# Sorted-token expert gated block followed by normalised FFN with routed LoRA experts

A Trainium2 kernel in raw Bass, and a series of changes to it. Each change is traced through the code, then its result is given.

Pool gathers token rows into `xg` as 19 items of 128 rows: 16 tiles plus three extras for tiles that an expert boundary cuts. In the item loop the vector engine takes statistics and normalises, Pool forms `rstd`, the tensor engine multiplies by the item's expert weights, the scalar engine applies Silu and makes the high halves of split operands, and `add_product` adds the gated result into `xg`. The tile phase normalises each tile again into `h2`, splits it into fp16 halves that SP transposes by DMA, multiplies by the FFN weights, routes over LoRA experts with a softmax and top two, and adds the scaled sum into `out`, for the last two tiles by way of `xg`. `stats`, `rstd`, `centre` and `h2` are single buffers reused by every tile. Counting semaphores such as `stats2_ready`, `rstd2_ready`, `h2_ready` and `h2_lo_ready` order their readers and writers, on one engine as well as across engines.

## The inputs

The reference program's inputs, by name, type and shape:

~~~text
x: float32 [4, 512, 512]
itok_BxS_13_99985: int32 [4, 512]
ctx_2048: float32 [4, 512, 512]
g_xattn: float32 [1]
g_ffn: float32 [1]
L0_ffn_W_base: float32 [512, 512]
L0_ffn_b_base: float32 [512]
L0_ffn_A_s: float32 [512, 16]
L0_ffn_B_s: float32 [16, 512]
L0_ffn_A_r: float32 [6, 512, 16]
L0_ffn_B_r: float32 [6, 16, 512]
L0_ffn_W_router: float32 [512, 6]
L0_ffn_b_router: float32 [6]
~~~

## The kernel

This version passes the check below. Parts that the changes do not touch are left out, as marked.

~~~python
from contextlib import ExitStack
import concourse.bass as bass
from concourse import mybir
ALU = mybir.AluOpType
ACT = mybir.ActivationFunctionType
AX = mybir.AxisListType
F32 = mybir.dt.float32
F32R = mybir.dt.float32r
F16 = mybir.dt.float16
BF16 = mybir.dt.bfloat16
I32 = mybir.dt.int32
P = 128
VOCAB = 25000
EPS = 1e-5
TOP_K = 2
WARM_UP = 29
WARM_BETWEEN = 5
EXTRA_AT = 8
def build_block(nc, x, ids, ct, gates, w_ffn, w_up, b_router, out):
    N, D = x.shape
    S = ct.shape[0]
    KC = D // P
    TILES = N // P
    EXTRAS = S - 1
    ITEMS = TILES + EXTRAS
    TPP = N // P
    PER_EXPERT = VOCAB // S
    E = b_router.shape[0]
    LORA = w_up.shape[0] - 1
    R = LORA // (E + 1)
    WN = w_ffn.shape[1]
    NA = (WN // 2 + 1) // 2 * 2
    NB = WN - NA
    BB = D - NA
    HR = BB + LORA
    assert NA <= 512 and NB <= 512 and LORA + 1 <= P and ITEMS == 19 and TILES == 16
    def tile_position(t):
        return t if t < EXTRA_AT else t + EXTRAS
    with ExitStack() as ctx:
        def sb(name, shape, dt=F32):
            return ctx.enter_context(nc.sbuf_tensor(name, shape, dt))
        def bank(name):
            return ctx.enter_context(nc.psum_tensor(name, [P, 512], F32))
        def sem(name):
            return ctx.enter_context(nc.semaphore(name))
        xg = sb("xg", [P, ITEMS * D])
        ct_split = sb("ct_split", [P, S * KC * 2 * D], F32R)
        ct_stage = sb("ct_stage", [P, S, KC, D])
        w_split = sb("w_split", [P, KC * 2 * WN], F16)
        up_split = sb("up_split", [LORA + 1, 2, D], F32R)
        w_stage = ct_stage[:, 0:2].rearrange("p s k n -> p (s k n)")[:, 0:KC * WN]
        up_stage = ct_stage[0:LORA + 1, 2, 0, :]
        h = sb("h", [P, D])
        scaled = [sb(f"scaled{turn}", [P, D]) for turn in range(3)]
        h2 = sb("h2", [P, D])
        centre = sb("centre", [P, 1])
        hT = sb("hT", [P, 2, D], F32R)
        silu = sb("silu", [P, D])
        act = sb("act", [P, D])
        actT = sb("actT", [P, 2, D], F32R)
        hT_1 = sb("hT_1", [P, 2, D], F32R)
        hTs = (hT, hT_1)
        h_split = [sb(f"h_split{slot}", [P, 2 * D], F16) for slot in range(2)]
        hT_half = [sb(f"hT_half{slot}", [P, 2 * KC, P], F16) for slot in range(2)]
        h2_split = [sb(f"h2_split{turn}", [P, 2 * D], F16) for turn in range(3)]
        h2T = [sb(f"h2T{turn}", [P, 2 * KC, P], F16) for turn in range(3)]
        hw = sb("hw", [P, LORA + 1])
        hwT = sb("hwT", [LORA + 1, 2, P], F32R)
        bn = sb("bn", [P, 6])
        stats = sb("stats", [P, 2])
        rstd = sb("rstd", [P, 1])
        var_eps = sb("var_eps", [P, 1])
        minus_half = sb("minus_half", [P, 1])
        gathered_mark = sb("gathered_mark", [P, 1])
        w_squares = sb("w_squares", [P, 1])
# ... lines 76 to 97 left out
        slot_tile = sb("slot_tile", [P, TPP], I32)
        tile_starts = sb("tile_starts", [P, TILES - 1])
        begun = sb("begun", [P, EXTRAS, TILES - 1])
        item_tile = sb("item_tile", [P, ITEMS])
        in_item = sb("in_item", [P, TPP, ITEMS])
# ... lines 103 to 178 left out
        LATE_KEY = S - 1
        DVE_ONEHOTS = TPP - 5
        def ct_half(s, half):
            ks = slice(half * KC // 2, (half + 1) * KC // 2)
            split = ct_split[:, s * KC * 2 * D:(s + 1) * KC * 2 * D].rearrange(
                "p (k h n) -> p k h n", k=KC, h=2)
            return ct_stage[:, s, ks], split[:, ks, 0, :], split[:, ks, 1, :]
        CONSTS = 13
        SUMMED = TILES - 2
        def target_done(t):
            return EXTRA_AT + EXTRAS if t < EXTRA_AT else t + EXTRAS + 1
        H2_POWER = 10
        H_POWER = 10
        DMA_FROM = 3
        W_LOAD_AT = 3
        W_SQUARE_AT = W_LOAD_AT + KC + 1
        W_SCALE_AT = W_SQUARE_AT + 1
        W_SPLIT_AT = W_SCALE_AT + 1
        W_TOP = 14
        S_TOTAL, S_INVERSE, S_W = 0, 1, 2
        def scale_of(which):
            return w_scale[:, which:which + 1].bitcast(F32)
        def cols(tensor, position, width=D):
            return tensor[:, bass.ds(position * width, width)]
        @block.sync
        def _(sp):
# ... lines 205 to 214 left out
            for l in range(TILES):
                sp.wait_ge(h2_lo_ready, l + 1)
                sp.dma_start_transpose(h2T[l % 3][:], h2_split[l % 3][:]).then_inc(h2T_landed[l % 3], 16)
            sp.wait_ge(x2_stored, 16 * SUMMED)
            for turn in range(3):
                sp.wait_ge(added[turn], 16 * len(range(turn, SUMMED, 3)))
            sp.wait_ge(out_stored, 16 * (TILES - SUMMED))
        @block.gpsimd
        def _(pool):
            nc.gpsimd.memset(before[:], 1.0).then_inc(pool_step, 1)
            nc.gpsimd.memset(scan_keep[:], 1.0).then_inc(pool_step, 1)
            nc.gpsimd.iota(iota_row[:], [[1, P]], base=0, channel_multiplier=0,
                           allow_small_or_imprecise_dtypes=True).then_inc(consts_ready, 1)
# ... lines 228 to 238 left out
            nc.gpsimd.iota(extra_key[:], [[1, EXTRAS]], base=1, channel_multiplier=0,
                           allow_small_or_imprecise_dtypes=True).then_inc(consts_ready, 1)
            nc.gpsimd.memset(ident[:], 0.0).then_inc(pool_step, 1)
            nc.gpsimd.memset(pair_least[:], 0.0).then_inc(pool_step, 1)
            pool.wait_ge(pool_step, 2)
            nc.gpsimd.affine_select(out=before[:], in_=before[:], compare_op=ALU.is_gt, fill=0.0,
                                    base=0, pattern=[[1, P]], channel_multiplier=-1
                                    ).then_inc(consts_ready, 1)
            keep = scan_keep[:].rearrange("p (s c) -> p s c", c=TPP)
            nc.gpsimd.affine_select(out=keep, in_=keep, compare_op=ALU.is_gt, fill=0.0, base=0,
                                    pattern=[[0, S], [1, TPP]], channel_multiplier=0
                                    ).then_inc(consts_ready, 1)
            pool.wait_ge(pool_step, 4)
            nc.gpsimd.affine_select(out=ident[:], in_=ident[:], compare_op=ALU.not_equal, fill=1.0,
                                    base=0, pattern=[[-1, P]], channel_multiplier=1
                                    ).then_inc(consts_ready, 1)
            nc.gpsimd.affine_select(out=pair_least[:], in_=pair_least[:], compare_op=ALU.is_ge,
                                    fill=-1.5e-38, base=0, pattern=[[-1, E], [1, E]],
                                    channel_multiplier=0).then_inc(consts_ready, 1)
            nc.gpsimd.memset(minus_half[:], -0.5).then_inc(consts_ready, 1)
            nc.gpsimd.memset(ones_f32[:], 1.0).then_inc(consts_ready, 1)
            pool.wait_ge(consts_ready, CONSTS)
            def root(n, done, step, divisor=1.0):
                nc.gpsimd.tensor_scalar(var_eps[:], stats[:, 1:2], EPS, divisor, ALU.add, ALU.mult
                                        ).then_inc(pool_step, 1)
                pool.wait_ge(pool_step, step)
                nc.gpsimd.tensor_tensor(rstd[:], var_eps[:], minus_half[:], ALU.pow).then_inc(done, 1)
                pool.wait_ge(done, n + 1)
            AHEAD = 4
            def gather(q):
                nc.gpsimd.indirect_dma_start(
                    cols(xg, q), None, x, bass.IndirectOffsetOnAxis(row_index[:, q:q + 1], 0)
                ).then_inc(x_landed[q], 16)
            def ct_lo(half):
                pool.wait_ge(ct_hi_ready, 2 * (S - 1) + half + 1)
                stage, hi, lo = ct_half(S - 1, half)
                if half:
                    pool.wait_ge(ct_lo_ready, S - 1)
                ins = nc.gpsimd.tensor_tensor(lo, stage, hi.bitcast(F32), ALU.subtract)
                if half:
                    ins.then_inc(ct_lo_ready, 1)
            pool.wait_ge(slot_lo_ready, 1)
            for c in range(DVE_ONEHOTS, TPP):
                nc.gpsimd.tensor_scalar(lo_onehot[:, c, :], iota_row[:], slot_lo[:, c:c + 1], None,
                                        ALU.is_equal).then_inc(pool_onehots_ready, 1)
            pool.wait_ge(rows_ready, 1)
            gather(0)
            gather(1)
            nc.gpsimd.memset(gathered_mark[:], 0.0).then_inc(first_gathered, 1)
            for q in range(2, AHEAD):
                gather(q)
            def store_x2(t):
                pool.wait_ge(x2_ready, target_done(t))
                q = tile_position(t)
                nc.gpsimd.indirect_dma_start(
                    out, bass.IndirectOffsetOnAxis(row_index[:, q:q + 1], 0), cols(xg, q), None
                ).then_inc(x2_stored, 16)
            next_gather, next_store = AHEAD, 0
            for n in range(ITEMS):
                pool.wait_ge(stats_ready, n + 1)
                root(n, rstd_ready, 4 + n + 1, 1.0 if n < DMA_FROM else 2.0 ** (-2 * H_POWER))
                if n == 1:
                    ct_lo(0)
                    ct_lo(1)
                else:
                    for q in range(next_gather, min(ITEMS, next_gather + (2 if n >= DMA_FROM else 1))):
                        gather(q)
                        next_gather = q + 1
                for t in range(next_store, min(SUMMED, next_store + 3)):
                    if target_done(t) <= n - 4:
                        store_x2(t)
                        next_store = t + 1
            def centred_root(n, step):
                nc.gpsimd.tensor_scalar(var_eps[:], stats[:, 1:2], EPS, 2.0 ** (-2 * H2_POWER), ALU.add, ALU.mult
                                        ).then_inc(pool_step, 1)
                pool.wait_ge(pool_step, step)
                if n:
                    pool.wait_ge(h2_ready, n)
                nc.gpsimd.tensor_tensor(rstd[:], var_eps[:], minus_half[:], ALU.pow).then_inc(pool_step, 1)
                pool.wait_ge(pool_step, step + 1)
                nc.gpsimd.tensor_scalar(centre[:], stats[:, 0:1], -1.0, rstd[:], ALU.mult, ALU.mult
                                        ).then_inc(rstd2_ready, 1)
                pool.wait_ge(rstd2_ready, n + 1)
            def tile_root(n):
                pool.wait_ge(stats2_ready, n + 1)
                centred_root(n, 4 + ITEMS + 2 * n + 1)
            def add_scaled(t):
                pool.wait_ge(scaled_ready, 2 * (t + 1))
                q = tile_position(t)
                nc.gpsimd.indirect_dma_start(
                    out, bass.IndirectOffsetOnAxis(row_index[:, q:q + 1], 0), scaled[t % 3][:], None,
                    compute_op=ALU.add).then_inc(added[t % 3], 16)
            tile_root(0)
            for n in (1, 2, 3):
                for t in range(next_store, min(SUMMED, next_store + 2)):
                    store_x2(t)
                    next_store = t + 1
                tile_root(n)
            for t in range(next_store, SUMMED):
                store_x2(t)
            for n in range(4, TILES + 3):
                if n < TILES:
                    tile_root(n)
                if n == 5:
                    pool.wait_ge(x2_stored, 16 * SUMMED)
                if 0 <= n - 5 < SUMMED:
                    add_scaled(n - 5)
            for t in range(SUMMED, TILES):
                pool.wait_ge(last_rows_ready, 2 * (t - SUMMED + 1))
                q = tile_position(t)
                nc.gpsimd.indirect_dma_start(
                    out, bass.IndirectOffsetOnAxis(row_index[:, q:q + 1], 0), cols(xg, q), None
                ).then_inc(out_stored, 16)
        @block.scalar
        def _(act_e):
            act_e.wait_ge(gates_loaded, 16)
            nc.scalar.activation(gates_t[:], gates_raw[:], ACT.Tanh).then_inc(gates_ready, 1)
            nc.scalar.preload_act_table(ACT.Silu)
            def ct_hi(s, half):
                act_e.wait_ge(ct_loaded[s], 16)
                stage, hi, lo = ct_half(s, half)
                nc.scalar.activation(hi, stage, ACT.Copy).then_inc(ct_hi_ready, 1)
            def w_hi(k):
                nc.scalar.activation(w_split[:, bass.ds(k * 2 * WN, WN)], cols(w_stage, k, WN), ACT.Copy,
                                     scale=scale_of(S_W)).then_inc(w_hi_ready, 1)
            def hT_hi(q, to=hT):
                act_e.wait_ge(hT_done, q + 1)
                nc.scalar.activation(to[:, 0], hT_ps[:], ACT.Copy).then_inc(hT_hi_ready, 1)
            def silu_of(q, bank=z_ps):
                act_e.wait_ge(z_done, q + 1)
                nc.scalar.activation(silu[:], bank[:], ACT.Silu).then_inc(silu_ready, 1)
            def actT_hi(q):
                act_e.wait_ge(actT_done, q + 1)
                nc.scalar.activation(actT[:, 0], actT_ps[:], ACT.Copy).then_inc(actT_hi_ready, 1)
            def landings_of(q):
                return len(range(q % 2 if q % 2 >= DMA_FROM else DMA_FROM + (q - DMA_FROM) % 2, q + 1, 2))
            def h_hi(q):
                act_e.wait_ge(h_ready, q + 1)
                if q >= DMA_FROM + 2:
                    act_e.wait_ge(hT_landed[q % 2], 16 * landings_of(q - 2))
                nc.scalar.activation(h_split[q % 2][:, 0:D], h[:], ACT.Copy).then_inc(h_hi_ready, 1)
            def widen(q):
                act_e.wait_ge(hT_landed[q % 2], 16 * landings_of(q))
                nc.scalar.activation(hTs[q % 2][:].rearrange("p a n -> p (a n)"),
                                     hT_half[q % 2][:].rearrange("p b t -> p (b t)"), ACT.Copy,
                                     scale=2.0 ** -H_POWER).then_inc(hT_ready, 1)
            def load_w(k):
                act_e.dma_start(cols(w_stage, k, WN), w_ffn[k * P:(k + 1) * P, :]).then_inc(w_loaded[k], 16)
            def h2_norm(l):
                act_e.wait_ge(rstd2_ready, l + 1)
                if l:
                    act_e.wait_ge(h2_lo_ready, l)
                nc.scalar.activation(h2[:], cols(xg, tile_position(l)), ACT.Identity, bias=centre[:], scale=rstd[:]
                                     ).then_inc(h2_ready, 1)
            def h2_hi(l):
                act_e.wait_ge(h2_ready, l + 1)
                nc.scalar.activation(h2_split[l % 3][:, 0:D], h2[:], ACT.Copy).then_inc(h2_hi_ready, 1)
            def expo(l):
                act_e.wait_ge(max_ready, l + 1)
                nc.scalar.activation(expd[:], logits[:], ACT.Exp, bias=neg_max[:],
                                     accum_out=exp_sum[:]).then_inc(exp_ready, 1)
            def hwT_hi(l):
                act_e.wait_ge(hwT_done, l + 1)
                nc.scalar.activation(hwT[:, 0], hwT_ps[0:LORA + 1, 0:P], ACT.Copy).then_inc(hwT_hi_ready, 1)
            def scale_a(t):
                act_e.wait_ge(up_done, t + 1)
                if t >= 3:
                    act_e.wait_ge(added[t % 3], 16 * (t // 3))
                nc.scalar.activation(scaled[t % 3][:, 0:NA], ffn_a[t % 3][:, 0:NA], ACT.Copy, scale=up_gate[:]
                                     ).then_inc(scaled_ready, 1)
            def scale_b(t):
                nc.scalar.activation(scaled[t % 3][:, NA:D], ffn_b[t % 3][:, 0:BB], ACT.Copy, scale=up_gate[:]
                                     ).then_inc(scaled_ready, 1)
            for s in range(LATE_KEY):
# ... lines 413 to 415 left out
            ct_hi(LATE_KEY, 0)
            ct_hi(LATE_KEY, 1)
            hT_hi(1, to=hT_1)
            silu_of(0)
            actT_hi(0)
            silu_of(1, z_1_ps)
            hT_hi(2)
            actT_hi(1)
            h_hi(3)
            h_hi(4)
            silu_of(2)
            widen(3)
            actT_hi(2)
            for q in range(3, ITEMS):
                if q + 2 < ITEMS:
                    h_hi(q + 2)
                if q + 1 < ITEMS:
                    widen(q + 1)
                if q >= ITEMS - 2:
                    h2_norm(q - ITEMS + 2)
                silu_of(q)
                if q == ITEMS - 1:
                    nc.scalar.preload_act_table(ACT.Exp)
                if q >= ITEMS - 2:
                    h2_hi(q - ITEMS + 2)
                if q == W_SQUARE_AT:
                    for k in range(KC):
                        act_e.wait_ge(w_loaded[k], 16)
                    nc.scalar.activation(w_split[:].bitcast(BF16)[:, 0:KC * WN], w_stage, ACT.Square,
                                         accum_out=w_squares[:]).then_inc(w_squared, 1)
                if W_SPLIT_AT <= q < W_SPLIT_AT + KC:
                    if q == W_SPLIT_AT:
                        act_e.wait_ge(w_scale_ready, 1)
                    w_hi(q - W_SPLIT_AT)
                if q == W_SPLIT_AT + KC:
                    act_e.wait_ge(up_loaded, 16)
                    nc.scalar.activation(up_split[:, 0], up_stage, ACT.Copy).then_inc(w_hi_ready, 1)
                actT_hi(q)
                if W_LOAD_AT <= q < W_LOAD_AT + KC:
                    if q == W_LOAD_AT:
                        act_e.wait_ge(ct_lo_ready, 3)
                    load_w(q - W_LOAD_AT)
                if q == W_LOAD_AT + KC:
                    act_e.dma_start(up_stage, w_up).then_inc(up_loaded, 16)
            h2_norm(2)
            h2_hi(2)
            for l in range(1, TILES):
                expo(l - 1)
                if l + 2 < TILES:
                    h2_norm(l + 2)
                    h2_hi(l + 2)
                if l >= 2:
                    scale_a(l - 2)
                    scale_b(l - 2)
                hwT_hi(l - 1)
            expo(TILES - 1)
            hwT_hi(TILES - 1)
        @block.tensor
        def _(pe):
            pe.wait_ge(consts_ready, CONSTS)
            pe.wait_ge(totals_ready, 1)
            nc.tensor.matmul(sort_ps[:, 0:S], before[:], totals[:], start=True, stop=False)
            nc.tensor.matmul(sort_ps[:, 0:S], ones[:], totals_before[:], start=False, stop=True)
            nc.tensor.matmul(sort_ps[:, S:2 * S], ones[:], totals_before[:], start=True, stop=True
                             ).then_inc(bases_done, 1)
            for c in range(TPP):
                if c < DVE_ONEHOTS:
                    pe.wait_ge(perm_in_ready, c + 1)
# ... lines 484 to 488 left out
            def keep_warm(count):
                for c in range(count):
                    nc.tensor.matmul(warm_ps[:], before[:],
                                     lo_onehot[:, 0:KC, :].rearrange("p a b -> p (a b)"), start=True, stop=True)
            keep_warm(WARM_UP)
            def hi_passes(ps, lhs, rhs, k):
                at = slice(k * P, (k + 1) * P)
                for part in (0, 1):
                    nc.tensor.matmul(ps, lhs[:, 0, at], rhs(part), start=(k == 0 and part == 0), stop=False)
            def lo_pass(ps, lhs, rhs, k):
                at = slice(k * P, (k + 1) * P)
                return nc.tensor.matmul(ps, lhs[:, 1, at], rhs(0), start=False, stop=(k == KC - 1))
            def ffn_hi_passes(ps, turn, rhs, k):
                for part in (0, 1):
                    nc.tensor.matmul(ps, h2T[turn][:, k], rhs(part), start=(k == 0 and part == 0), stop=False)
            def ffn_lo_pass(ps, turn, rhs, k):
                return nc.tensor.matmul(ps, h2T[turn][:, KC + k], rhs(0), start=False, stop=(k == KC - 1))
            def transpose_chunks(ps, src):
                for k in range(KC):
                    at = slice(k * P, (k + 1) * P)
                    last = nc.tensor.transpose(ps[:, at], src[:, at], ident[:])
                return last
            def expert_weights(key, k):
                return lambda part: ct_split[:, bass.ds(((key * KC + k) * 2 + part) * D, D)]
            def expert_hi(ps, lhs, key):
                for k in range(KC):
                    hi_passes(ps[:], lhs, expert_weights(key, k), k)
            def expert_lo(ps, lhs, key):
                for k in range(KC):
                    last = lo_pass(ps[:], lhs, expert_weights(key, k), k)
                return last
            def key_of(q):
                return pe.value_load(key_table[0:1, bass.ds(q, 1)], min_val=0, max_val=S - 1)
            def transpose_h(q):
                pe.wait_ge(h_ready, q + 1)
                transpose_chunks(hT_ps, h).then_inc(hT_done, 1)
            def product_z(q, slot):
                key = key_of(q)
                pe.wait_ge(hT_ready, q - DMA_FROM + 1)
                expert_hi(z_ps, hTs[slot], key)
                expert_lo(z_ps, hTs[slot], key).then_inc(z_done, 1)
            def product_y(q, key=None, bank_used=True, between=None):
                if key is None:
                    key = key_of(q)
                if bank_used:
                    pe.wait_ge(x2_ready, q)
                pe.wait_ge(actT_hi_ready, q + 1)
                expert_hi(y_ps, actT, key)
                if between is not None:
                    between()
                pe.wait_ge(actT_lo_ready, q + 1)
                expert_lo(y_ps, actT, key).then_inc(y_done, 1)
            def transpose_act(q):
                pe.wait_ge(act_ready, q + 1)
                transpose_chunks(actT_ps, act).then_inc(actT_done, 1)
            def w_cols(k, part, lo_col, hi_col):
                at = (k * 2 + part) * WN
                return w_split[:, at + lo_col:at + hi_col]
            def ffn_bank(turn, which):
                lo_col, hi_col = ((0, NA), (NA, WN))[which]
                ps = (ffn_a, ffn_b)[which][turn][:, 0:hi_col - lo_col]
                return ps, lambda k: lambda part: w_cols(k, part, lo_col, hi_col)
            BANK_A, BANK_B = 0, 1
            def ffn_hi(turn, k, banks=(BANK_A, BANK_B)):
                for which in banks:
                    ps, weights_of = ffn_bank(turn, which)
                    ffn_hi_passes(ps, turn, weights_of(k), k)
            def ffn_lo(turn, banks=(BANK_A, BANK_B), ks=range(KC)):
                for k in ks:
                    for which in banks:
                        ps, weights_of = ffn_bank(turn, which)
                        last = ffn_lo_pass(ps, turn, weights_of(k), k)
                return last
            def transpose_hw(l):
                pe.wait_ge(hw_ready, l + 1)
                nc.tensor.transpose(hwT_ps[0:LORA + 1, 0:P], hw[:], ident[:]).then_inc(hwT_done, 1)
# ... lines 565 to 604 left out
            def item(q, slot):
                product_z(q, slot)
                product_y(q - 1)
                transpose_act(q)
# ... lines 609 to 626 left out
            def tile(l, turn, landing, bank_used=True):
                if bank_used:
                    pe.wait_ge(scaled_ready, 2 * (l - 2))
                pe.wait_ge(h2T_landed[turn], 16 * landing)
                for k in range(KC):
                    ffn_hi(turn, k)
                transpose_hw(l - 1)
                ffn_lo(turn).then_inc(ffn_done, 1)
                product_up(l - 1, (turn + 2) % 3)
            tile(1, 1, 1, bank_used=False)
            pe.wait_ge(x2_ready, ITEMS)
            tile(2, 2, 1, bank_used=False)
            with pe.Fori(1, TILES // 3) as turns:
# ... lines 640 to 658 left out
        def _(dve):
            steps = [0]
            def after(ins, *meanwhile):
                steps[0] += 1
                ins.then_inc(dve_step, 1)
                dve.wait_ge(dve_step, steps[0])
# ... lines 665 to 671 left out
            def ct_lo(s, half):
                dve.wait_ge(ct_hi_ready, 2 * s + half + 1)
                stage, hi, lo = ct_half(s, half)
                ins = tt(lo, stage, hi.bitcast(F32), ALU.subtract)
                if half:
                    ins.then_inc(ct_lo_ready, 1)
            def reach(slots):
                return tt(reached[:], slots[:].unsqueeze(2).to_broadcast([P, ITEMS, S - 1]),
                          sort_ps[:, S + 1:2 * S].unsqueeze(1).to_broadcast([P, ITEMS, S - 1]), ALU.is_ge)
            def count_reached(keys):
                return nc.vector.tensor_reduce(keys[:], reached[:], axis=AX.X, op=ALU.add)
# ... lines 683 to 692 left out
            nc.vector.tensor_tensor_scan(
                totals_before[:, 1:S], scan_ones[:, 1:S], rank[:, 0:S - 1, TPP - 1], 0.0,
                ALU.mult, ALU.add).then_inc(totals_ready, 1)
            dve.wait_ge(bases_done, 1)
            after(tt(begun[:], sort_ps[:, S + 1:2 * S].unsqueeze(2).to_broadcast([P, EXTRAS, TILES - 1]),
# ... lines 698 to 704 left out
            after(ts(slot[:], slot1[:], -1.0, None, ALU.add),
                  reach(first_slot))
            ts(slot_lo[:], slot[:], P - 1, None, ALU.bitwise_and).then_inc(slot_lo_ready, 1)
            after(ts(slot_tile[:], slot[:], P.bit_length() - 1, None, ALU.logical_shift_right),
                  tt(target_table[:], item_tile[:], past_extras[:], ALU.add))
# ... lines 710 to 726 left out
            def gates_of_rows():
                after(reach(row_slot))
                after(count_reached(row_key))
                after(tt(gate_mask[:], row_key[:], item_key[:], ALU.is_equal))
                after(tt(gate_mask[:, extra], gate_mask[:, extra], starts_inside[:], ALU.mult))
                dve.wait_ge(gates_ready, 1)
                after(ts(gate_mask[:], gate_mask[:], gates_t[:, 0:1], None, ALU.mult))
            def item_stats(q):
                dve.wait_ge(x_landed[q], 16)
                if q >= DMA_FROM:
                    dve.wait_ge(stats_ready, q)
                nc.vector.bn_stats(bn[:], cols(xg, q)).then_inc(bn_ready, 1)
            def aggregate(done):
                nc.vector.bn_aggr(stats[:], bn[:]).then_inc(done, 1)
            def item_norm(q):
                dve.wait_ge(rstd_ready, q + 1)
                ts(h[:], cols(xg, q), stats[:, 0:1], rstd[:],
                   ALU.subtract, ALU.mult).then_inc(h_ready, 1)
            def hT_lo(q, to=hT):
                dve.wait_ge(hT_hi_ready, q + 1)
                tt(to[:, 1], hT_ps[:], to[:, 0].bitcast(F32), ALU.subtract).then_inc(hT_lo_ready, 1)
            def h_lo(q):
                dve.wait_ge(h_hi_ready, q - DMA_FROM + 1)
                tt(h_split[q % 2][:, D:], h[:], h_split[q % 2][:, 0:D], ALU.subtract).then_inc(h_lo_ready, 1)
            def item_aggregate(q):
                dve.wait_ge(bn_ready, q + 1)
                aggregate(stats_ready)
            def activate(q, bn_sem=None, bn_count=0, bank=z_ps):
                if bn_sem is not None:
                    dve.wait_ge(bn_sem, bn_count)
                dve.wait_ge(silu_ready, q + 1)
                tt(act[:], bank[:], silu[:], ALU.mult).then_inc(act_ready, 1)
            def actT_lo(q):
                dve.wait_ge(actT_hi_ready, q + 1)
                tt(actT[:, 1], actT_ps[:], actT[:, 0].bitcast(F32), ALU.subtract).then_inc(actT_lo_ready, 1)
            def add_product(q, target):
                dve.wait_ge(y_done, q + 1)
                rows = cols(xg, target)
                nc.vector.scalar_tensor_tensor(rows, y_ps[:], gate_mask[:, bass.ds(q, 1)], rows,
                                               ALU.mult, ALU.add).then_inc(x2_ready, 1)
            def target_of(q):
                return dve.value_load(target_table[0:1, bass.ds(q, 1)], min_val=0, max_val=ITEMS - 1)
            def first_rows(q):
                item_stats(q)
                dve.wait_ge(bn_ready, q + 1)
                aggregate(stats_ready)
            def w_lo(k):
                dve.wait_ge(w_hi_ready, k + 1)
                nc.vector.scalar_tensor_tensor(
                    w_split[:, bass.ds((k * 2 + 1) * WN, WN)], cols(w_stage, k, WN), scale_of(S_W),
                    w_split[:, bass.ds(k * 2 * WN, WN)], ALU.mult, ALU.subtract).then_inc(w_lo_ready, 1)
            def w_scales():
                dve.wait_ge(w_totalled, 1)
                after(cp(w_total[:], squares_ps[:, 0:1]))
                after(ts(w_power[:, 0:1], w_total[:].bitcast(I32), 23, None, ALU.logical_shift_right))
                after(ts(w_power[:, 1:2], w_power[:, 0:1], 1.0, None, ALU.add))
                after(ts(w_power[:, 2:3], w_power[:, 1:2], 1, None, ALU.logical_shift_right))
                ts(w_power[:, S_INVERSE:S_INVERSE + 1], w_power[:, 2:3],
                   float(127 - W_TOP - H2_POWER - 63), None, ALU.add)
                ts(w_power[:, S_TOTAL:S_TOTAL + 1], w_power[:, 2:3], -1.0,
                   float(127 + W_TOP + H2_POWER + 63), ALU.mult, ALU.add)
                after(ts(w_power[:, 3:4], w_power[:, 2:3], -1.0, float(127 + W_TOP + 63), ALU.mult, ALU.add))
                after(cp(w_power[:, S_W:S_W + 1], w_power[:, 3:4]))
                after(ts(w_scale[:], w_power[:], 23, None, ALU.logical_shift_left))
                dve.wait_ge(gates_ready, 1)
                ts(up_gate[:], gates_t[:, 1:2], scale_of(S_INVERSE), None, ALU.mult).then_inc(w_scale_ready, 1)
                cp(hw[:, LORA:], scale_of(S_TOTAL))
            ct_lo(1, 0)
# ... lines 795 to 806 left out
            item_norm(2)
            actT_lo(0)
            def product_of(q):
                if EXTRA_AT <= q < EXTRA_AT + EXTRAS:
                    dve.wait_ge(x2_ready, q)
                    add_product(q, target_of(q))
                else:
                    add_product(q, q)
# ... lines 815 to 820 left out
            add_product(0, 0)
            actT_lo(1)
            item_stats(4)
            h_lo(3)
            item_aggregate(4)
            item_norm(4)
            item_stats(5)
            activate(2)
            h_lo(4)
            item_aggregate(5)
            add_product(1, 1)
            item_norm(5)
            actT_lo(2)
            def tile_stats(l):
                if l:
                    dve.wait_ge(stats2_ready, l)
                nc.vector.bn_stats(bn[:], cols(xg, tile_position(l))).then_inc(bn2_ready, 1)
            def tile_aggregate(l):
                dve.wait_ge(bn2_ready, l + 1)
                if l:
                    dve.wait_ge(rstd2_ready, l)
                aggregate(stats2_ready)
            def h2_lo(l):
                dve.wait_ge(h2_hi_ready, l + 1)
                tt(h2_split[l % 3][:, D:], h2[:], h2_split[l % 3][:, 0:D], ALU.subtract).then_inc(h2_lo_ready, 1)
            RSTEPS = 7
            def route(l, turn):
                ps = ffn_b[turn]
                n = [l * RSTEPS]
                def done(ins):
                    n[0] = n[0] + 1
                    ins.then_inc(router_step, 1)
                    dve.wait_ge(router_step, n[0])
                dve.wait_ge(ffn_done, l + 1)
                done(nc.vector.scalar_tensor_tensor(logits[:], ps[:, HR:HR + E], scale_of(S_INVERSE), br[:],
                                                    ALU.mult, ALU.add))
                nc.vector.tensor_reduce(neg_max[:], logits[:], axis=AX.X, op=ALU.max, negate=True
                                        ).then_inc(max_ready, 1)
                tt(pair_diff[:], logits[:].unsqueeze(1).to_broadcast([P, E, E]),
                   logits[:].unsqueeze(2).to_broadcast([P, E, E]), ALU.subtract).then_inc(router_step, 1)
                n[0] = n[0] + 1
                dve.wait_ge(router_step, n[0])
                done(tt(beats[:], pair_diff[:], pair_least[:], ALU.is_gt))
                done(nc.vector.tensor_reduce(beaten_by[:], beats[:], axis=AX.X, op=ALU.add))
                dve.wait_ge(exp_ready, l + 1)
                nc.vector.reciprocal(exp_inv[:], exp_sum[:]).then_inc(router_step, 1)
                n[0] = n[0] + 1
                done(nc.vector.scalar_tensor_tensor(chosen[:], beaten_by[:], float(TOP_K), expd[:],
                                                    ALU.is_lt, ALU.mult))
                done(ts(weights[:, 1:], chosen[:], exp_inv[:], None, ALU.mult))
                tt(hw[:, 0:LORA].rearrange("p (e r) -> p e r", r=R),
                   ps[:, BB:BB + LORA].rearrange("p (e r) -> p e r", r=R),
                   weights[:].unsqueeze(2).to_broadcast([P, E + 1, R]), ALU.mult).then_inc(hw_ready, 1)
            def hwT_lo(l):
                dve.wait_ge(hwT_hi_ready, l + 1)
                tt(hwT[:, 1], hwT_ps[0:LORA + 1, 0:P], hwT[:, 0].bitcast(F32), ALU.subtract
                   ).then_inc(hwT_lo_ready, 1)
            for q in range(3, ITEMS):
                if q == EXTRA_AT + 1:
                    for ahead in range(EXTRA_AT, ITEMS):
                        dve.wait_ge(x_landed[ahead], 16)
                if q + 2 < ITEMS:
                    h_lo(q + 2)
                if q + 3 < ITEMS:
                    item_stats(q + 3)
                else:
                    tile_stats(q + 3 - ITEMS)
                activate(q)
                if q + 3 < ITEMS:
                    item_aggregate(q + 3)
                else:
                    tile_aggregate(q + 3 - ITEMS)
                if q + 3 < ITEMS:
                    item_norm(q + 3)
                    dve.wait_ge(h_ready, q + 4)
                product_of(q - 1)
                if q >= ITEMS - 2:
                    h2_lo(q + 2 - ITEMS)
                actT_lo(q)
                if q == W_SCALE_AT:
                    w_scales()
                if W_SPLIT_AT <= q < W_SPLIT_AT + KC:
                    w_lo(q - W_SPLIT_AT)
                if q == W_SPLIT_AT + KC:
                    dve.wait_ge(w_hi_ready, KC + 1)
                    tt(up_split[:, 1], up_stage, up_split[:, 0].bitcast(F32), ALU.subtract).then_inc(w_lo_ready, 1)
            tile_stats(3)
            h2_lo(2)
            tile_aggregate(3)
            dve.wait_ge(br_loaded, 16)
            for l in range(1, TILES):
                route(l - 1, (l - 1) % 3)
                if l == 1:
                    add_product(ITEMS - 1, ITEMS - 1)
                if l + 3 < TILES:
                    tile_stats(l + 3)
                    tile_aggregate(l + 3)
                if l + 2 < TILES:
                    h2_lo(l + 2)
                hwT_lo(l - 1)
            def add_up(l, turn, each_bank=False):
                dve.wait_ge(up_done, l + 1)
                q = tile_position(l)
                for ps, lo_col, hi_col in ((ffn_a[turn], 0, NA), (ffn_b[turn], NA, D)):
                    if each_bank and lo_col > 0:
                        dve.wait_ge(up_done, l + 2)
                    rows = xg[:, q * D + lo_col:q * D + hi_col]
                    nc.vector.scalar_tensor_tensor(rows, ps[:, 0:hi_col - lo_col], up_gate[:], rows,
                                                   ALU.mult, ALU.add).then_inc(last_rows_ready, 1)
            route(TILES - 1, 0)
            add_up(TILES - 2, 2)
            hwT_lo(TILES - 1)
            add_up(TILES - 1, 0, each_bank=True)
def kernel(x, itok_BxS_13_99985, ctx_2048, g_xattn, g_ffn, L0_ffn_W_base, L0_ffn_b_base, L0_ffn_A_s,
           L0_ffn_B_s, L0_ffn_A_r, L0_ffn_B_r, L0_ffn_W_router, L0_ffn_b_router):
# ... lines 936 to 938 left out
    D = x.shape[-1]
# ... lines 940 to 954 left out
    args = [nc.dram_tensor(name, a.shape, mybir.dt.from_np(a.dtype), kind="ExternalInput").ap()
            for name, a in arrays.items()]
    out = nc.dram_tensor("out", arrays["x_rows"].shape, F32, kind="ExternalOutput").ap()
# ... lines 958 to 961 left out
~~~

## The check

Each version is built for the chip and then run in the instruction-level simulator with its race detector on. The run must end, and the outputs must be finite and agree with the reference within bounds. A version can fail by a data race (a PSUM bank conflict among them), a semaphore race, a deadlock, NaN or inf, wrong values, a read of memory that it has not written, or a refusal by the build. The simulator fills memory that was never written with NaN and refuses most reads of bytes that still belong to an earlier tile.

## Change 1, to the kernel above

~~~diff
--- before.py
+++ after.py
@@ -53,7 +53,6 @@
         h = sb("h", [P, D])
         scaled = [sb(f"scaled{turn}", [P, D]) for turn in range(3)]
         h2 = sb("h2", [P, D])
-        centre = sb("centre", [P, 1])
         hT = sb("hT", [P, 2, D], F32R)
         silu = sb("silu", [P, D])
         act = sb("act", [P, D])
@@ -308,20 +307,9 @@
                     if target_done(t) <= n - 4:
                         store_x2(t)
                         next_store = t + 1
-            def centred_root(n, step):
-                nc.gpsimd.tensor_scalar(var_eps[:], stats[:, 1:2], EPS, 2.0 ** (-2 * H2_POWER), ALU.add, ALU.mult
-                                        ).then_inc(pool_step, 1)
-                pool.wait_ge(pool_step, step)
-                if n:
-                    pool.wait_ge(h2_ready, n)
-                nc.gpsimd.tensor_tensor(rstd[:], var_eps[:], minus_half[:], ALU.pow).then_inc(pool_step, 1)
-                pool.wait_ge(pool_step, step + 1)
-                nc.gpsimd.tensor_scalar(centre[:], stats[:, 0:1], -1.0, rstd[:], ALU.mult, ALU.mult
-                                        ).then_inc(rstd2_ready, 1)
-                pool.wait_ge(rstd2_ready, n + 1)
             def tile_root(n):
                 pool.wait_ge(stats2_ready, n + 1)
-                centred_root(n, 4 + ITEMS + 2 * n + 1)
+                root(n, rstd2_ready, 4 + ITEMS + n + 1, 2.0 ** (-2 * H2_POWER))
             def add_scaled(t):
                 pool.wait_ge(scaled_ready, 2 * (t + 1))
                 q = tile_position(t)
@@ -384,12 +372,6 @@
                                      scale=2.0 ** -H_POWER).then_inc(hT_ready, 1)
             def load_w(k):
                 act_e.dma_start(cols(w_stage, k, WN), w_ffn[k * P:(k + 1) * P, :]).then_inc(w_loaded[k], 16)
-            def h2_norm(l):
-                act_e.wait_ge(rstd2_ready, l + 1)
-                if l:
-                    act_e.wait_ge(h2_lo_ready, l)
-                nc.scalar.activation(h2[:], cols(xg, tile_position(l)), ACT.Identity, bias=centre[:], scale=rstd[:]
-                                     ).then_inc(h2_ready, 1)
             def h2_hi(l):
                 act_e.wait_ge(h2_ready, l + 1)
                 nc.scalar.activation(h2_split[l % 3][:, 0:D], h2[:], ACT.Copy).then_inc(h2_hi_ready, 1)
@@ -431,8 +413,6 @@
                     h_hi(q + 2)
                 if q + 1 < ITEMS:
                     widen(q + 1)
-                if q >= ITEMS - 2:
-                    h2_norm(q - ITEMS + 2)
                 silu_of(q)
                 if q == ITEMS - 1:
                     nc.scalar.preload_act_table(ACT.Exp)
@@ -457,12 +437,10 @@
                     load_w(q - W_LOAD_AT)
                 if q == W_LOAD_AT + KC:
                     act_e.dma_start(up_stage, w_up).then_inc(up_loaded, 16)
-            h2_norm(2)
             h2_hi(2)
             for l in range(1, TILES):
                 expo(l - 1)
                 if l + 2 < TILES:
-                    h2_norm(l + 2)
                     h2_hi(l + 2)
                 if l >= 2:
                     scale_a(l - 2)
@@ -838,8 +816,12 @@
             def tile_aggregate(l):
                 dve.wait_ge(bn2_ready, l + 1)
                 if l:
-                    dve.wait_ge(rstd2_ready, l)
+                    dve.wait_ge(h2_ready, l)
                 aggregate(stats2_ready)
+            def h2_norm(l):
+                dve.wait_ge(rstd2_ready, l + 1)
+                ts(h2[:], cols(xg, tile_position(l)), stats[:, 0:1], rstd[:],
+                   ALU.subtract, ALU.mult).then_inc(h2_ready, 1)
             def h2_lo(l):
                 dve.wait_ge(h2_hi_ready, l + 1)
                 tt(h2_split[l % 3][:, D:], h2[:], h2_split[l % 3][:, 0:D], ALU.subtract).then_inc(h2_lo_ready, 1)
@@ -885,6 +867,8 @@
                     item_stats(q + 3)
                 else:
                     tile_stats(q + 3 - ITEMS)
+                if q >= ITEMS - 2:
+                    h2_norm(q + 2 - ITEMS)
                 activate(q)
                 if q + 3 < ITEMS:
                     item_aggregate(q + 3)
@@ -894,9 +878,9 @@
                     item_norm(q + 3)
                     dve.wait_ge(h_ready, q + 4)
                 product_of(q - 1)
+                actT_lo(q)
                 if q >= ITEMS - 2:
                     h2_lo(q + 2 - ITEMS)
-                actT_lo(q)
                 if q == W_SCALE_AT:
                     w_scales()
                 if W_SPLIT_AT <= q < W_SPLIT_AT + KC:
@@ -904,6 +888,7 @@
                 if q == W_SPLIT_AT + KC:
                     dve.wait_ge(w_hi_ready, KC + 1)
                     tt(up_split[:, 1], up_stage, up_split[:, 0].bitcast(F32), ALU.subtract).then_inc(w_lo_ready, 1)
+            h2_norm(2)
             tile_stats(3)
             h2_lo(2)
             tile_aggregate(3)
@@ -912,6 +897,8 @@
                 route(l - 1, (l - 1) % 3)
                 if l == 1:
                     add_product(ITEMS - 1, ITEMS - 1)
+                if l + 2 < TILES:
+                    h2_norm(l + 2)
                 if l + 3 < TILES:
                     tile_stats(l + 3)
                     tile_aggregate(l + 3)
~~~

The h2 normalisation moves from the scalar engine to the vector engine, reading `stats` and `rstd` directly; `centre` and `centred_root` go, and `tile_root` calls `root`. Two things are to be checked: whether `stats` and `rstd` stay unchanged until `h2_norm(l)` has read them, and whether `h2` is rewritten only after `h2_hi` and `h2_lo` of the previous tile have read it.

`tile_aggregate(l)` is the tile phase's only writer of `stats`, and it waits for `h2_ready` at l. `h2_norm(l - 1)` gives that count after its own wait for `rstd2_ready` at l. Pool's `root(l, ...)` rewrites `rstd` only once `stats2_ready` is l + 1, which that aggregate raises. Both buffers stand until they have been read.

`h2` is read by `h2_hi` and `h2_lo`. In q = 17 the vector queue holds `tile_aggregate(1)`, `product_of(16)`, `actT_lo(17)`, `h2_lo(0)`; in q = 18 follow `tile_stats(2)` and `h2_norm(1)`. `h2_lo(0)` waited for `h2_hi_ready`, so the scalar reader is finished. `h2_norm(1)` waits only for `rstd2_ready` at 2, which leads back through Pool to `tile_aggregate(1)`, three instructions before `h2_lo(0)`.

Nothing on the vector engine waits for `h2_lo_ready`, so the write of `h2` races with the read in `h2_lo(0)`. The Trainium skill (VectorE: DVE Perf Modes) counts one intervening Vector instruction as enough even for a read after a write, and `tile_stats(2)` intervenes; for this pair only the detector's semaphore rule is broken.

Verdict: it fails with a data race.

Result: the version failed with a data race.

~~~text
RaceCondition: Single-core race (core 0)
WRITE(h2) without proper synchronization with prior op READ(h2) which is DVE instruction #206, but this WRITE is only synchronized with DVE instructions through #203.
Prior Instruction I-3450 : DVE TensorTensor wait:S[h2_hi_ready]>=1 out=[dt.float16@h2_split0_set+512:[[1024, 128], [1, 512]]] in=[dt.float32@h2_set:[[512, 128], [1, 512]], dt.float16@h2_split0_set:[[1024, 128], [1, 512]]] op=AluOpType.subtract  update:S[h2_lo_ready]++1
[cut]
~~~

## Change 2, to the kernel above

~~~diff
--- before.py
+++ after.py
@@ -15,7 +15,7 @@
 TOP_K = 2
 WARM_UP = 29
 WARM_BETWEEN = 5
-EXTRA_AT = 8
+EXTRA_AT = 6
 def build_block(nc, x, ids, ct, gates, w_ffn, w_up, b_router, out):
     N, D = x.shape
     S = ct.shape[0]
@@ -890,10 +890,10 @@
                     item_aggregate(q + 3)
                 else:
                     tile_aggregate(q + 3 - ITEMS)
+                product_of(q - 1)
                 if q + 3 < ITEMS:
+                    dve.wait_ge(x2_ready, q)
                     item_norm(q + 3)
-                    dve.wait_ge(h_ready, q + 4)
-                product_of(q - 1)
                 if q >= ITEMS - 2:
                     h2_lo(q + 2 - ITEMS)
                 actT_lo(q)
~~~

`EXTRA_AT` goes from 8 to 6, and `item_norm(q + 3)` moves behind `product_of(q - 1)` with a wait on `x2_ready` in place of the one on `h_ready`. Two things are to be checked: whether Pool can issue every gather before the vector engine waits for all of `x_landed`, and whether `item_norm`'s accesses to `xg`, `stats`, `rstd` and `h` stay ordered against neighbouring writes.

Pool issues gathers 0 to 3 before its item loop. Trip n = 0 adds 4, n = 1 none, n = 2 adds 5, and from n = 3 each trip adds two, so gather 18 follows `root(9, ...)`, which needs `stats_ready` at 10. `item_aggregate(9)` stands in q = 6, and the `x_landed` waits open q = 7. No `store_x2` intervenes: `target_done(t)` is at least 9, which needs n = 13. Every landing is reachable.

`x2_ready` at q means `add_product(q - 1)` is done, so an extra's write to any `xg` position precedes `item_norm(q + 3)`. In the next iteration `h_lo(q + 3)` waits for `h_hi(q + 3)`, which waited for `h_ready` at q + 4. It stands ahead of `item_aggregate(q + 4)` and the next add, so `stats`, `xg`, and `rstd` by way of `stats_ready`, are rewritten only after `item_norm(q + 3)` has read them.

`item_norm(q + 3)` writes `h` after `rstd_ready` at q + 4, hence after `item_aggregate(q + 3)`, behind `h_lo(q + 2)` on the strict FIFO queue. `h_lo(q + 2)` itself waited for `h_hi(q + 2)`. Both readers of `h` are finished.

Verdict: it passes the check.

Result: the version passed the check.

## Change 3, to the kernel above

~~~diff
--- before.py
+++ after.py
@@ -838,8 +838,14 @@
             def tile_aggregate(l):
                 dve.wait_ge(bn2_ready, l + 1)
                 if l:
-                    dve.wait_ge(rstd2_ready, l)
+                    dve.wait_ge(h2_ready, l)
                 aggregate(stats2_ready)
+            def h2_norm(l):
+                dve.wait_ge(rstd2_ready, l + 1)
+                if l:
+                    dve.wait_ge(h2_lo_ready, l)
+                ts(h2[:], cols(xg, tile_position(l)), stats[:, 0:1], rstd[:],
+                   ALU.subtract, ALU.mult).then_inc(h2_ready, 1)
             def h2_lo(l):
                 dve.wait_ge(h2_hi_ready, l + 1)
                 tt(h2_split[l % 3][:, D:], h2[:], h2_split[l % 3][:, 0:D], ALU.subtract).then_inc(h2_lo_ready, 1)
~~~

`tile_aggregate(l)` now waits on `h2_ready` instead of `rstd2_ready`, and an `h2_norm` that nothing calls is defined in the vector block. Two things are to be checked: whether the scalar engine can bring `h2_ready` to `l` without work queued behind `tile_aggregate(l)`, and whether Pool has finished reading `stats` when `aggregate` overwrites it.

The increments of `h2_ready` come from the scalar block's `h2_norm`; the vector block's emits no instruction. On the scalar queue `h2_norm(0)` and `h2_norm(1)` precede `silu_of(17)` and `silu_of(18)`. `activate(17)` and `activate(18)` wait for those and stand ahead of aggregates 1 and 2. `h2_norm(2)` needs `h2_lo(1)` and `tile_root(2)`; the root needs `tile_aggregate(2)`, and the stores before it need `x2_ready` at 17 at most, from `product_of(16)`. All of this is queued before aggregate 3. In the loop `h2_norm(l + 2)` needs `expo(l - 1)`, fed by `route(l - 1)`, and also `h2_lo(l + 1)` and `tile_aggregate(l + 2)`; these stand before `tile_aggregate(l + 3)`. No circle closes.

Pool reads `stats` twice for tile l - 1: for `var_eps`, then for `centre`, with `pool_step` waits between. The `centre` instruction raises `rstd2_ready` to l. The scalar `h2_norm(l - 1)` waits for that count before it can raise `h2_ready` to l. Both Pool reads are therefore complete when `aggregate` writes, and the scalar `h2_norm` reads `centre` and `rstd`, never `stats`.

Verdict: it passes the check.

Result: the version passed the check.

## Change 4, on top of change 3

~~~diff
--- before.py
+++ after.py
@@ -838,12 +838,10 @@
             def tile_aggregate(l):
                 dve.wait_ge(bn2_ready, l + 1)
                 if l:
-                    dve.wait_ge(h2_ready, l)
+                    dve.wait_ge(rstd2_ready, l)
                 aggregate(stats2_ready)
             def h2_norm(l):
                 dve.wait_ge(rstd2_ready, l + 1)
-                if l:
-                    dve.wait_ge(h2_lo_ready, l)
                 ts(h2[:], cols(xg, tile_position(l)), stats[:, 0:1], rstd[:],
                    ALU.subtract, ALU.mult).then_inc(h2_ready, 1)
             def h2_lo(l):
~~~

`tile_aggregate(l)` waits on `rstd2_ready` again instead of `h2_ready`, and the vector block's `h2_norm` loses its wait on `h2_lo_ready`. Two things are to be checked: whether `rstd2_ready` reaching `l` means that every reader of the previous `stats` has finished, and whether each write of `h2` that is executed still follows `h2_lo` of the previous tile.

In the tile phase `stats` is read only by Pool's `centred_root`: `stats[:, 1:2]` for `var_eps` and `stats[:, 0:1]` for `centre`. Pool waits on `pool_step` between the two, and the `centre` instruction alone increments `rstd2_ready`, once per tile. A count of l therefore means both reads for tile l - 1 are complete. The last item-phase reader, `item_norm(18)`, is followed in q = 15 by a wait for `h_ready` at 19, ahead of `tile_aggregate(0)` in q = 16. The count is reachable: `tile_root(l - 1)` needs `stats2_ready` at l from the aggregate before, and `h2_ready` at l - 1.

The vector block's `h2_norm` has no call, so its missing wait emits nothing. The 16 writes of `h2` come from the scalar block: tiles 0 and 1 in q = 17 and 18, then `h2_norm(2)`, then `h2_norm(l + 2)` for tiles 3 to 15. That function keeps `act_e.wait_ge(h2_lo_ready, l)`, and l increments mean `h2_lo(l - 1)` has finished. `h2_lo(l - 1)` in turn waited for `h2_hi_ready` at l, so both readers precede the write.

Verdict: it passes the check.

Result: the version passed the check.

## Change 5, on top of change 4

~~~diff
--- before.py
+++ after.py
@@ -53,7 +53,6 @@
         h = sb("h", [P, D])
         scaled = [sb(f"scaled{turn}", [P, D]) for turn in range(3)]
         h2 = sb("h2", [P, D])
-        centre = sb("centre", [P, 1])
         hT = sb("hT", [P, 2, D], F32R)
         silu = sb("silu", [P, D])
         act = sb("act", [P, D])
@@ -308,20 +307,9 @@
                     if target_done(t) <= n - 4:
                         store_x2(t)
                         next_store = t + 1
-            def centred_root(n, step):
-                nc.gpsimd.tensor_scalar(var_eps[:], stats[:, 1:2], EPS, 2.0 ** (-2 * H2_POWER), ALU.add, ALU.mult
-                                        ).then_inc(pool_step, 1)
-                pool.wait_ge(pool_step, step)
-                if n:
-                    pool.wait_ge(h2_ready, n)
-                nc.gpsimd.tensor_tensor(rstd[:], var_eps[:], minus_half[:], ALU.pow).then_inc(pool_step, 1)
-                pool.wait_ge(pool_step, step + 1)
-                nc.gpsimd.tensor_scalar(centre[:], stats[:, 0:1], -1.0, rstd[:], ALU.mult, ALU.mult
-                                        ).then_inc(rstd2_ready, 1)
-                pool.wait_ge(rstd2_ready, n + 1)
             def tile_root(n):
                 pool.wait_ge(stats2_ready, n + 1)
-                centred_root(n, 4 + ITEMS + 2 * n + 1)
+                root(n, rstd2_ready, 4 + ITEMS + n + 1, 2.0 ** (-2 * H2_POWER))
             def add_scaled(t):
                 pool.wait_ge(scaled_ready, 2 * (t + 1))
                 q = tile_position(t)
@@ -384,12 +372,6 @@
                                      scale=2.0 ** -H_POWER).then_inc(hT_ready, 1)
             def load_w(k):
                 act_e.dma_start(cols(w_stage, k, WN), w_ffn[k * P:(k + 1) * P, :]).then_inc(w_loaded[k], 16)
-            def h2_norm(l):
-                act_e.wait_ge(rstd2_ready, l + 1)
-                if l:
-                    act_e.wait_ge(h2_lo_ready, l)
-                nc.scalar.activation(h2[:], cols(xg, tile_position(l)), ACT.Identity, bias=centre[:], scale=rstd[:]
-                                     ).then_inc(h2_ready, 1)
             def h2_hi(l):
                 act_e.wait_ge(h2_ready, l + 1)
                 nc.scalar.activation(h2_split[l % 3][:, 0:D], h2[:], ACT.Copy).then_inc(h2_hi_ready, 1)
@@ -431,8 +413,6 @@
                     h_hi(q + 2)
                 if q + 1 < ITEMS:
                     widen(q + 1)
-                if q >= ITEMS - 2:
-                    h2_norm(q - ITEMS + 2)
                 silu_of(q)
                 if q == ITEMS - 1:
                     nc.scalar.preload_act_table(ACT.Exp)
@@ -457,12 +437,10 @@
                     load_w(q - W_LOAD_AT)
                 if q == W_LOAD_AT + KC:
                     act_e.dma_start(up_stage, w_up).then_inc(up_loaded, 16)
-            h2_norm(2)
             h2_hi(2)
             for l in range(1, TILES):
                 expo(l - 1)
                 if l + 2 < TILES:
-                    h2_norm(l + 2)
                     h2_hi(l + 2)
                 if l >= 2:
                     scale_a(l - 2)
@@ -889,6 +867,8 @@
                     item_stats(q + 3)
                 else:
                     tile_stats(q + 3 - ITEMS)
+                if q >= ITEMS - 2:
+                    h2_norm(q + 2 - ITEMS)
                 activate(q)
                 if q + 3 < ITEMS:
                     item_aggregate(q + 3)
@@ -898,9 +878,9 @@
                     item_norm(q + 3)
                     dve.wait_ge(h_ready, q + 4)
                 product_of(q - 1)
+                actT_lo(q)
                 if q >= ITEMS - 2:
                     h2_lo(q + 2 - ITEMS)
-                actT_lo(q)
                 if q == W_SCALE_AT:
                     w_scales()
                 if W_SPLIT_AT <= q < W_SPLIT_AT + KC:
@@ -908,6 +888,7 @@
                 if q == W_SPLIT_AT + KC:
                     dve.wait_ge(w_hi_ready, KC + 1)
                     tt(up_split[:, 1], up_stage, up_split[:, 0].bitcast(F32), ALU.subtract).then_inc(w_lo_ready, 1)
+            h2_norm(2)
             tile_stats(3)
             h2_lo(2)
             tile_aggregate(3)
@@ -916,6 +897,8 @@
                 route(l - 1, (l - 1) % 3)
                 if l == 1:
                     add_product(ITEMS - 1, ITEMS - 1)
+                if l + 2 < TILES:
+                    h2_norm(l + 2)
                 if l + 3 < TILES:
                     tile_stats(l + 3)
                     tile_aggregate(l + 3)
~~~

The h2 normalisation moves from the scalar engine to the vector engine's `h2_norm`, `root` replaces `centred_root`, and `tile_aggregate(l)` keeps its wait on `rstd2_ready`. Two things are to be checked: whether `h2` is rewritten only after the previous `h2_hi` and `h2_lo` have read it, and whether `h2_norm(l - 1)` is ordered before the next writes of `stats` and `rstd`.

`h2_hi(l - 1)` is finished before `h2_norm(l)`, because `h2_lo(l - 1)`, ahead on the vector queue, waited for `h2_hi_ready` at l. For l = 1, `h2_lo(l - 1)` has no such cover: `rstd2_ready` at 2 leads back to `tile_aggregate(1)`, queued before `h2_lo(0)`. That is a fault, but it is first reached in q = 18.

In q = 17 the vector queue holds `tile_stats(1)`, `h2_norm(0)`, `activate(17)`, `tile_aggregate(1)`. `h2_norm(0)` reads `stats` and raises `h2_ready`. `tile_aggregate(1)` waits for `bn2_ready` at 2, given by `tile_stats(1)`, and `rstd2_ready` at 1, which the norm itself needed. `activate(17)` waits for `silu_of(17)`, which precedes `h2_hi(0)` on the scalar queue.

So no wait covers `h2_norm(0)`, and the write of `stats` races with its read. `rstd` holds: `root(1, ...)` waits for `stats2_ready` at 2, raised behind the norm. On a chip the strict FIFO queue, with `activate(17)` between, likely keeps this read ahead; the detector wants a wait or an explicit drain.

Verdict: it fails with a data race.

Result: the version failed with a data race.

~~~text
RaceCondition: Single-core race (core 0)
WRITE(stats) without proper synchronization with prior op READ(stats) which is DVE instruction #201, but this WRITE is only synchronized with DVE instructions through #200.
Prior Instruction I-3439 : DVE TensorScalarPtr wait:S[rstd2_ready]>=1 out=[dt.float32@h2_set:[[512, 128], [1, 512]]] in=[dt.float32@xg_set:[[9728, 128], [1, 512]], dt.float32@stats_set:[[2, 128], [1, 1]], dt.float32@rstd_set:[[1, 128], [1, 1]]] op0=AluOpType.subtract reverse0=False op1=AluOpType.mult reverse1=False apply_transpose=False is_tensor_scalar_addr=False is_scalar_tensor_tensor=False is_tensor_tensor_scan=False negate_second_output=False  update:S[h2_ready]++1
[cut]
~~~

## Change 6, to the kernel above

~~~diff
--- before.py
+++ after.py
@@ -304,7 +304,7 @@
                     for q in range(next_gather, min(ITEMS, next_gather + (2 if n >= DMA_FROM else 1))):
                         gather(q)
                         next_gather = q + 1
-                for t in range(next_store, min(SUMMED, next_store + 3)):
+                for t in range(next_store, min(SUMMED, next_store + 2)):
                     if target_done(t) <= n - 4:
                         store_x2(t)
                         next_store = t + 1
~~~

Pool's item loop now issues at most two `store_x2` calls per item instead of three, leaving more for the code after it. Two things are to be checked: whether all `SUMMED` stores are still issued before the wait on `x2_stored` that precedes `add_scaled`, and whether the `x2_ready` waits of the later stores can be met without needing a `tile_root` queued behind them.

`SUMMED` is 14, and `target_done(t)` is 11 for t below 8 and t + 4 from there on. The condition `target_done(t) <= n - 4` first holds at n = 15, so trips 15, 16, 17 and 18 issue two stores each: t = 0 to 7. The loop `for n in (1, 2, 3):` then issues 8 and 9, 10 and 11, 12 and 13, one pair before each `tile_root(n)`. Nothing is left for the loop behind it. All 14 stores stand before the wait for `16 * SUMMED`, 224, at `n == 5`.

The pair before `tile_root(1)` needs `x2_ready` at 13 at most and the pair before `tile_root(2)` needs 15. `product_of(12)` and `product_of(14)` give these in q = 13 and 15, before any tile aggregate. The last pair needs 17, from `product_of(16)` in q = 17. Ahead of it stand `tile_aggregate(1)`, which needs `rstd2_ready` at 1, and `activate(17)`, whose `silu_of(17)` follows the scalar `h2_norm(0)` and so needs the same count. `tile_root(0)` supplies it, and Pool issues that root before all three pairs. No store depends on a root queued behind it.

Verdict: it passes the check.

Result: the version passed the check.
